# A change to a kernel

A Trainium2 kernel in raw Bass. Each change is traced through the code before it is run; then its result is given, and at the end why.

## The inputs

From the reference program:

~~~python
kernel_name = 'mk_seq_postln_d1_jaxref_r4_f3a9bd'
_drawn_inputs = setup_inputs
def setup_inputs(seed: int=0):
    np.random.seed(seed)
    _w = jnp.asarray
    def _L0_attn_setup():
        import jax, jax.numpy as jnp
        import numpy as np
        B, L, D = (2, 512, 256)
        H = 16
        DH = D // H
        def rope_tables(seq_len, dim):
            inv_freq = 1.0 / 10000.0 ** (jnp.arange(0, dim, 2, dtype=jnp.float32) / dim)
            t = jnp.arange(seq_len, dtype=jnp.float32)
            freqs = jnp.outer(t, inv_freq)
            emb = jnp.concatenate([freqs, freqs], -1)
            return (jnp.cos(emb), jnp.sin(emb))
        def rotate_half(x):
            x1, x2 = (x[..., :x.shape[-1] // 2], x[..., x.shape[-1] // 2:])
            return jnp.concatenate([-x2, x1], axis=-1)
        key = jax.random.key(seed)
        k1, k2, k3 = jax.random.split(key, 3)
        x = jax.random.normal(k1, (B, L, D), dtype=jnp.float32)
        Wqkv = jax.random.normal(k2, (D, 3 * D), dtype=jnp.float32) / np.sqrt(D)
        Wo = jax.random.normal(k3, (D, D), dtype=jnp.float32) / np.sqrt(D)
        return {'x': x, 'Wqkv': Wqkv, 'Wo': Wo}
    _L0_attn_in = _L0_attn_setup()
    def _L0_ffn_setup():
        import jax, jax.numpy as jnp
        import numpy as np
        D, H, O, E, TOPK = (256, 1024, 256, 8, 2)
        B, S = (4, 256)
        key = jax.random.key(seed)
        ks = jax.random.split(key, 12)
        std = 0.02
        return {'hidden_states': jax.random.normal(ks[0], (B, S, D), dtype=jnp.float32), 'norm_weight': jnp.ones((D,), dtype=jnp.float32), 'router_w': jax.random.normal(ks[1], (E, D), dtype=jnp.float32) * std, 'sw1': jax.random.normal(ks[2], (D, H), dtype=jnp.float32) * (1.0 / np.sqrt(D)), 'sb1': jnp.zeros((H,), dtype=jnp.float32), 'sw2': jax.random.normal(ks[3], (H, O), dtype=jnp.float32) * (1.0 / np.sqrt(H)), 'sb2': jnp.zeros((O,), dtype=jnp.float32), 'ew1': jax.random.normal(ks[4], (E, D, H), dtype=jnp.float32) * (1.0 / np.sqrt(D)), 'eb1': jnp.zeros((E, H), dtype=jnp.float32), 'ew2': jax.random.normal(ks[5], (E, H, O), dtype=jnp.float32) * (1.0 / np.sqrt(H)), 'eb2': jnp.zeros((E, O), dtype=jnp.float32)}
    _L0_ffn_in = _L0_ffn_setup()
    _d = {'L0_attn_x': _L0_attn_in['x'], 'L0_attn_Wqkv': _L0_attn_in['Wqkv'], 'L0_attn_Wo': _L0_attn_in['Wo'], 'L0_ffn_norm_weight': _L0_ffn_in['norm_weight'], 'L0_ffn_router_w': _L0_ffn_in['router_w'], 'L0_ffn_sw1': _L0_ffn_in['sw1'], 'L0_ffn_sb1': _L0_ffn_in['sb1'], 'L0_ffn_sw2': _L0_ffn_in['sw2'], 'L0_ffn_sb2': _L0_ffn_in['sb2'], 'L0_ffn_ew1': _L0_ffn_in['ew1'], 'L0_ffn_eb1': _L0_ffn_in['eb1'], 'L0_ffn_ew2': _L0_ffn_in['ew2'], 'L0_ffn_eb2': _L0_ffn_in['eb2']}
    _x0 = _d['L0_attn_x']
    _d['L0_attn_x'] = jax.random.normal(jax.random.fold_in(jax.random.key(seed), 1), (8, 512, 256), dtype=_x0.dtype)
    del _x0
    return _d
def setup_inputs(seed=0):
    import zlib
    import numpy as np
    out = dict(_drawn_inputs(seed))
    spreads = {'L0_ffn_norm_weight': (1.0, 0.2),
     'L0_ffn_sb1': (0.0, 0.1),
     'L0_ffn_sb2': (0.0, 0.1),
     'L0_ffn_eb1': (0.0, 0.1),
     'L0_ffn_eb2': (0.0, 0.1)}
    factors = {}
    for name, (base, spread) in spreads.items():
        noise = np.random.default_rng([zlib.crc32(name.encode()), seed]).standard_normal(out[name].shape)
        drawn = base * np.exp(spread * noise) if base else spread * noise
        out[name] = jnp.asarray(drawn.astype(out[name].dtype))
    for name, factor in factors.items():
        out[name] = (out[name] * factor).astype(out[name].dtype)
    return out
~~~

## The kernel

This version passes the check below. Parts that the changes do not touch are left out, as marked.

~~~python
from contextlib import ExitStack
import concourse.bass as bass
from concourse import mybir
import numpy as np
F32 = mybir.dt.float32
F32R = mybir.dt.float32r
BF16 = mybir.dt.bfloat16
U32 = mybir.dt.uint32
I32 = mybir.dt.int32
ALU = mybir.AluOpType
ACT = mybir.ActivationFunctionType
AX_X = mybir.AxisListType.X
P = 128
class Steps:
    def __init__(self, nc, ctx, tag):
        self.nc, self.ctx, self.tag = nc, ctx, tag
    def sb(self, name, shape, dt):
        return self.ctx.enter_context(self.nc.sbuf_tensor(f"{self.tag}_{name}", shape, dt))
    def ps(self, name, shape, dt):
        return self.ctx.enter_context(self.nc.psum_tensor(f"{self.tag}_{name}", shape, dt))
    def sem(self, name):
        return self.ctx.enter_context(self.nc.semaphore(f"{self.tag}_{name}"))
def attention(nc, xT, Wqkv, rope_cos, rope_sin, attn_out, slots_x):
    D, T = xT.shape
    DH, L = rope_cos.shape[2], P * rope_cos.shape[1]
    H = D // DH
    B = T // L
    NT = L // P
    DC = D // P
    G = 4
    HG = H // G
    U = G * NT
    NG = B * HG
    TERMS = 6
    KR = TERMS * DH
    SCALE = float(DH) ** -0.5
# ... lines 37 to 47 left out
    RING = 4
    PR = 8
    assert NT == HG and NG % BODY == 0 and U == 16
    Q_PIECES, K_PIECES = (1, 1, 1, 2, 2, 3), (1, 2, 3, 1, 2, 1)
    assert len(Q_PIECES) == len(K_PIECES) == TERMS
    with ExitStack() as ctx:
        a = Steps(nc, ctx, "att")
        w = a.sb("w", [P, DC, 3 * D], F32)
        cos = a.sb("cos", [P, NT, DH], F32)
        sin = a.sb("sin", [P, NT, DH], F32)
        xt = a.sb("xt", [P, 2, DC, L], F32)
        wh = a.sb("wh", [P, DC, 3 * D], F32R)
        wl = a.sb("wl", [P, DC, 3 * D], F32R)
        xh = a.sb("xh", [P, 2, DC, L], F32R)
        xl = a.sb("xl", [P, 2, DC, L], F32R)
        zero = a.sb("zero", [P, 2048], F32)
# ... lines 64 to 66 left out
        qk = a.sb("qk", [P, RING, G, 2, L], BF16)
        V = a.sb("V", [P, 2, NT, H, 32], F32)
        prob = a.sb("prob", [P, PR, L], F32)
        mx = a.sb("mx", [P, 2, U], F32)
        mrest = a.sb("mrest", [P, U], F32)
        mstk = a.sb("mstk", [P, U, 32], BF16)
# ... lines 73 to 76 left out
        oT = a.sb("oT", [P, L], F32)
        rden = a.sb("rden", [P, U], F32)
        ob = a.sb("ob", [P, 2, NT, D], F32)
        psA = [a.ps(f"psA{i}", [P, L], F32) for i in range(3)]
        A_BANK = [0, 1, 2] * 5 + [1]
        psB = [a.ps(f"psB{i}", [P, L], F32) for i in range(2)]
        psV = a.ps("psV", [P, L], F32)
        psT = a.ps("psT", [P, 2, L], BF16)
        psX = a.ps("psX", [P, 512], F32)
        psXt = psX[:, :].bitcast(BF16)
        s_w = a.sem("w_loaded")
        s_x = [a.sem(f"x_loaded{i}") for i in range(2)]
        s_wh, s_wl = a.sem("w_hi"), a.sem("w_lo")
        s_xh, s_xl = a.sem("x_hi"), a.sem("x_lo")
        s_const = a.sem("constants")
        s_init = a.sem("init")
        s_zero = a.sem("slots_zeroed")
        s_amm = a.sem("score_rows")
# ... lines 95 to 119 left out
        def at(it, v, per_group):
            return v if it is None else v + it * (per_group * BODY)
        def wait(eng, it, s, v, per_group):
            if it is None and v <= 0:
                return
            assert v > 0, (v, s)
            eng.wait_ge(s, at(it, v, per_group))
        def groups(eng, period, after_loop=None):
            for p in range(-QK_LEAD, HEAD):
                period(p, None)
            with eng.Fori(0, PASSES) as it:
                for p in range(HEAD, HEAD + BODY):
                    period(p, it)
            if after_loop is not None:
# ... lines 134 to 138 left out
        def heads_of(t):
            return t[:, :].rearrange("p (h d) -> p h d", d=DH)
        def terms(stack, b, t):
            return stack[:, b % 2, t].rearrange("p i h (m d) -> p (i h) m d", d=DH)
        block = ctx.enter_context(nc.Block())
        @block.sync
        def _(sp):
# ... lines 146 to 156 stand in the diff
                    sp.dma_start(xt[:, k, :, :], x_seq[bass.ds(2 + k + i * 2, 1)].rearrange("o p c l -> p (o c) l")).then_inc(s_x[k], 16)
                    sp.wait_ge(s_onrm, HG * (k + 1) + i * (2 * HG))
                    sp.dma_start(out_seq[bass.ds(k + i * 2, 1)].rearrange("o p t d -> p (o t) d"), ob[:, k, :, :]).then_inc(s_ost[k], 16)
            for k in range(2):
                sp.wait_ge(s_onrm, HG * (B - 1 + k))
# ... lines 162 to 167 stand in the diff
                lambda: pool.memset(ident[:, :], 0.0),
                lambda: pool.affine_select(out=ident[:, :], in_=ident[:, :], compare_op=ALU.not_equal, fill=1.0,
                                           base=0, pattern=[[-1, P]], channel_multiplier=1),
                lambda: pool.memset(identf[:, :], 0.0),
# ... lines 172 to 186 stand in the diff
                pool.tensor_tensor(xl[:, b % 2], xt[:, b % 2], xh[:, b % 2].bitcast(F32), ALU.subtract).then_inc(s_xl, 1)
            def period(p, it):
                tile = p + QK_LEAD
# ... lines 190 to 196 left out
                pool.tensor_tensor(heads_of(r1), heads_of(rr), st[:, :, 0, :], ALU.subtract).then_inc(s_r1, 1)
                wait(pool, it, s_p2, tile + 1, 1)
                pool.tensor_tensor(st[:, 0:H, 5, :], heads_of(r1)[:, 0:H], st[:, 0:H, 4, :], ALU.subtract).then_inc(s_p3, 1)
                wait(pool, it, s_p3, tile + 1, 1)
# ... lines 201 to 215 stand in the diff
                if qt == 0:
                    wait(pe, it, s_tev, h + 1, G)
                back = next(d for d in range(1, U) if A_BANK[(n - d) % U] == A_BANK[n % U])
                wait(pe, it, s_max, n - back + 1, U)
                r = qk[0:KR, g % RING, h % G]
                pe.matmul(psA[A_BANK[n % U]][:, :], r[:, 0, qt * P:(qt + 1) * P], r[:, 1, :], start=True, stop=True).then_inc(s_amm, 1)
            def score_cols(n, it):
                g, u = n // U, n % U
                kt, j = u // G, u % G
                if u % 2 == 0 and u < G:
                    wait(pe, it, s_mev, 2 * g + 1 + u // 2, 2)
                wait(pe, it, s_exp, n - 1, U)
                r = qk[:, g % RING, j]
                pe.matmul(psB[n % 2][:, :], r[:, 1, kt * P:(kt + 1) * P], r[:, 0, :], start=True, stop=True).then_inc(s_bmm, 1)
            def turn_head(h, half, it):
                g, b = h // G, h // H
                if half == 0:
# ... lines 233 to 238 stand in the diff
                    m.then_inc(s_tmm, 1)
            QK, OUT, VALUE, MAX0, MAX1 = range(5)
            def take_psX(p, use, it):
                if it is not None:
# ... lines 243 to 249 left out
            def turn_max(g, half, it):
# ... lines 251 to 253 left out
                for k in range(U // 2):
                    m = pe.transpose(psXt[96:128, k * P:(k + 1) * P], mstk[:, half * (U // 2) + k, :], ident[:, :])
                m.then_inc(s_mtr, 1)
            def add_pv(g, kt, it):
# ... lines 258 to 262 left out
                n = g * U + kt * G
                wait(pe, it, s_exp, n + G, U)
                for j in range(G):
                    m = pe.matmul(psV[32 * j:32 * j + 32, :], V[:, b % 2, kt, hg * G + j, :], prob[:, (n + j) % PR, :],
# ... lines 267 to 274 left out
            def project(tile, c, it, value):
                b, t = tile // NT, tile % NT
                if c == 0:
                    take_psX(tile - (V_LEAD if value else QK_LEAD), VALUE if value else QK, it)
                    if t == 0 and not value:
                        pe.wait_ge(s_xl, b + 1 if it is None else b + 1 + it * 2)
                o, cols = (psX[:, 0:D], slice(2 * D, 3 * D)) if value else (psX[:, :], slice(0, 2 * D))
                rows = slice(t * P, (t + 1) * P)
                pe.matmul(o, xh[:, b % 2, c, rows], wh[:, c, cols], start=(c == 0), stop=False)
                pe.matmul(o, xh[:, b % 2, c, rows], wl[:, c, cols], start=False, stop=False)
                m = pe.matmul(o, xl[:, b % 2, c, rows], wh[:, c, cols], start=False, stop=(c == DC - 1))
                if c == DC - 1:
                    m.then_inc(s_vmm if value else s_qmm, 1)
            def period(p, it):
                for u in range(U):
# ... lines 290 to 295 left out
                    if valid(k // 4, NG * G) and k % 4 < 2:
                        turn_head(k // 4, k % 4, it)
                    if u % G == ADD_PV and valid(n - ADD_PV - G, NG * U):
                        add_pv((n - ADD_PV - G) // U, ((n - ADD_PV - G) % U) // G, it)
# ... lines 300 to 310 left out
        def _(act):
            def exps(n, it):
                wait(act, it, s_bmm, n + 1, U)
                if n % G == 0:
                    wait(act, it, s_pv, n // G + 1 - PR // G, NT)
                act.activation(prob[:, n % PR, :], psB[n % 2][:, :], ACT.Exp, scale=SCALE).then_inc(s_exp, 1)
            def copy_head(h, it):
                g = h // G
                wait(act, it, s_tmm, h + 1, G)
                act.activation(qk[0:KR, g % RING, h % G, :, :], psT[0:KR, :, :], ACT.Copy).then_inc(s_tev, 1)
            def copy_out(g, it):
                wait(act, it, s_pv, NT * (g + 1), NT)
                act.activation(oT[:, :], psV[:, :], ACT.Copy).then_inc(s_oev, 1)
            def copy_v(tile, it):
# ... lines 325 to 328 left out
                act.activation(V[:, b % 2, t, :, 0:DH], psX[:, 0:D].rearrange("p (h d) -> p h d", d=DH), ACT.Copy).then_inc(s_vev, 1)
            def spread(tile, it):
                b, t = tile // NT, tile % NT
                q, k = (stack[:, b % 2, t, i].rearrange("p h (m d) -> p h m d", d=DH) for i in range(2))
                wait(act, it, s_qsp, tile + 1, 1)
                act.activation(q[:, :, 1:3, :], q[:, :, 0:1, :].to_broadcast([P, H, 2, DH]), ACT.Copy)
                act.activation(k[:, :, 3:6:2, :], k[:, :, 0:1, :].to_broadcast([P, H, 2, DH]), ACT.Copy)
                act.activation(q[:, :, 3, :], q[:, :, 4, :], ACT.Copy)
                act.activation(k[:, :, 1, :], k[:, :, 4, :], ACT.Copy).then_inc(s_stk, 1)
            def x_hi(b, it):
                v = 16 * (b // 2 + 1)
                act.wait_ge(s_x[b % 2], v if it is None else v + it * 16)
                wait(act, it, s_vmm, NT * (b - 1), 1)
                act.activation(xh[:, b % 2], xt[:, b % 2], ACT.Copy).then_inc(s_xh, 1)
# ... lines 343 to 348 stand in the diff
                    if u == SPLIT_X and (p + QK_LEAD + 1) % NT == 0 and valid(p + QK_LEAD + 1, NT * B):
                        x_hi((p + QK_LEAD + 1) // NT, it)
                    if valid(n, NG * U):
                        exps(n, it)
                    k = n + T_LEAD
                    if valid(k // 4, NG * G) and k % 4 == 2:
# ... lines 355 to 363 left out
        def _(dve):
            LINKS = 4
            done = [0]
            def link(ins):
                ins.then_inc(s_dve, 1)
                done[0] += 1
            def linked(it, back=0):
                wait(dve, it, s_dve, done[0] - back, LINKS)
# ... lines 372 to 375 left out
            def split_max(g, k, it):
                m = mx[:, g % 2, :]
                if k == 0:
                    wait(dve, it, s_max, U * (g + 1), U)
                    wait(dve, it, s_mtr, 2 * g, 2)
                    link(dve.tensor_scalar(mstk[:, :, 0], m, -1.0, None, ALU.mult))
                elif k == 1:
                    linked(it)
                    link(dve.scalar_tensor_tensor(mrest[:, :], m, -1.0, mstk[:, :, 0], ALU.mult, ALU.subtract))
                elif k == 2:
                    linked(it)
                    link(dve.tensor_copy(mstk[:, :, 1], mrest[:, :]))
                else:
                    linked(it)
                    dve.tensor_tensor(mstk[:, :, 2], mrest[:, :], mstk[:, :, 1], ALU.subtract).then_inc(s_msp, 1)
            def copy_max(g, half, it):
                wait(dve, it, s_mtr, 2 * g + half + 1, 2)
                dve.tensor_copy(qk[96:128, g % RING, 2 * half:2 * half + 2, 0, :],
                                psXt[96:128, :].rearrange("p (j l) -> p j l", l=L)).then_inc(s_mev, 1)
            def norm_out(g, k, it):
                b, hg = g // HG, g % HG
                o = psX[:, :].rearrange("p (n c) -> p n c", c=32)
                if k == 0:
                    wait(dve, it, s_otr, g + 1, 1)
                    link(dve.reciprocal(rden[:, :], o[:, :, DH]))
                else:
                    linked(it)
                    if hg == 0:
                        v = 16 * (b // 2)
                        if it is not None:
# ... lines 406 to 408 left out
                    dve.tensor_tensor(ob[:, b % 2, :, hg * G * DH:(hg + 1) * G * DH].rearrange("p t (j d) -> p t j d", d=DH),
                                      o[:, :, 0:DH].rearrange("p (t j) d -> p t j d", j=G),
                                      rden[:, :].rearrange("p (t j) -> p t j", j=G).unsqueeze(3).to_broadcast([P, NT, G, DH]),
                                      ALU.mult).then_inc(s_onrm, 1)
            def rope(tile, k, it):
                b, t = tile // NT, tile % NT
                x, half = heads_of(psX), DH // 2
                def table(tb, c0, c1):
                    return tb[:, t, c0:c1].unsqueeze(1).to_broadcast([P, 2 * H, c1 - c0])
                if k == 0:
                    wait(dve, it, s_qmm, tile + 1, 1)
                    wait(dve, it, s_rr, tile, 1)
                    dve.tensor_tensor(heads_of(rc), x, table(cos, 0, DH), ALU.mult)
                elif k == 1:
                    dve.tensor_tensor(heads_of(rs)[:, :, 0:half], x[:, :, half:], table(sin, 0, half), ALU.mult)
                else:
                    dve.tensor_tensor(heads_of(rs)[:, :, half:], x[:, :, 0:half], table(sin, half, DH), ALU.mult).then_inc(s_qrd, 1)
            def piece_1(tile, it):
                b, t = tile // NT, tile % NT
                wait(dve, it, s_rr, tile + 1, 1)
                if t == 0:
                    wait(dve, it, s_tmm, H * (b - 1), G)
                dve.tensor_copy(terms(stack, b, t)[:, :, 0, :], heads_of(rr)).then_inc(s_p1, 1)
            def piece_2(tile, it):
# ... lines 433 to 444 stand in the diff
                    n = p * U + u
                    if u == COPY_MAX[1] % U and valid(p, NG):
                        copy_max(p, 1, it)
                    if u == COPY_MAX[0] and valid(p + 1, NG):
# ... lines 449 to 466 left out
def norm_and_route(nc, x, attn, Wo, norm_w, router_wT, sw1, sb1c, sw2, sb2, rows, m):
    T, D = x.shape
    DC, NT = D // P, 4
    E = router_wT.shape[1]
    NB = T // (NT * P)
    TILES = NB * NT
    SWP = DC * sw1.shape[1] // 512
    SPLIT_FROM = 6
    with ExitStack() as ctx:
# ... lines 476 to 494 left out
        s_w = a.sem("weights")
# ... lines 496 to 518 left out
        def _(sp):
            sp.dma_start(wo[:, :, :], Wo.rearrange("(c p) n -> p c n", p=P)).then_inc(s_w, 16)
            sp.dma_start(rw[:, :, :], router_wT.rearrange("(c p) e -> p c e", p=P)).then_inc(s_w, 16)
            sp.dma_start(nw[:, :], norm_w.partition_broadcast(P)).then_inc(s_w, 16)
# ... lines 523 to 537 left out
        def _(pool):
            for k, step in enumerate((
                lambda: pool.memset(ident[:, :], 0.0),
                lambda: pool.affine_select(out=ident[:, :], in_=ident[:, :], compare_op=ALU.not_equal, fill=1.0,
                                           base=0, pattern=[[-1, P]], channel_multiplier=1),
# ... lines 543 to 547 left out
            pool.wait_ge(s_w, 48)
            pool.wait_ge(s_sw, 64)
            for i in range(TILES):
                pool.wait_ge(s_x1, i + 1)
                pool.tensor_tensor(rows[:, i, :], m.acc[:, i, :], nw[:, :], ALU.mult).then_inc(s_xw, 1)
                if SPLIT_FROM - 5 <= i < SPLIT_FROM - 5 + 4 * SWP and (i - SPLIT_FROM + 5) % 2 == 0:
                    q = (i - SPLIT_FROM + 5) // 2
                    pool.wait_ge(s_swh, q + 1)
                    pool.tensor_tensor(m.sw_lo[q // SWP][:, q % SWP, :], sw[q // SWP][:, q % SWP, :],
                                       m.sw_hi[q // SWP][:, q % SWP, :].bitcast(F32), ALU.subtract).then_inc(s_swl, 1)
# ... lines 558 to 563 left out
        def _(pe):
            pe.wait_ge(s_id, 2)
            pe.wait_ge(s_w, 48)
# ... lines 567 to 605 left out
        def _(act):
            act.wait_ge(s_id, 4)
            for slot in range(SLOTS):
                turn, dev, rms, scale, norm, route = stages(slot, (0, 2, 3, 5, 6, 7))
                if turn is not None:
# ... lines 611 to 614 left out
                    act.activation(aT[:, i % 2, :], psT[i % 2][:, 0:D], ACT.Copy).then_inc(s_tcp, 1)
                if SPLIT_FROM <= slot < SPLIT_FROM + 4 * SWP and (slot - SPLIT_FROM) % 2 == 0:
                    q = (slot - SPLIT_FROM) // 2
                    act.wait_ge(s_sw, 64)
                    act.activation(m.sw_hi[q // SWP][:, q % SWP, :], sw[q // SWP][:, q % SWP, :], ACT.Copy).then_inc(s_swh, 1)
                if dev is not None:
                    i = dev
                    act.wait_ge(s_var, i + 1)
                    act.activation(sd[:, i % 4, 0:1], mv[:, i % 4, 1:2], ACT.Sqrt, bias=eps[:, 0:1]).then_inc(s_sd, 1)
                if rms is not None:
                    i = rms
                    act.wait_ge(s_ms, i + 1)
                    act.activation(sd[:, i % 4, 2:3], ms[:, i % 4, :], ACT.Sqrt, bias=eps[:, 1:2]).then_inc(s_rms, 1)
                if scale is not None:
# ... lines 629 to 631 left out
                    act.activation(rows[:, i, :], rows[:, i, :], ACT.Identity, scale=sd[:, i % 4, 3:4]).then_inc(s_row, 1)
                if norm is not None:
                    i = norm
                    act.wait_ge(s_ntr, i + 1)
                    act.activation(m.rowsT[:, :, i * P:(i + 1) * P], psN[i % 2][:, 0:D].rearrange("p (c q) -> p c q", c=DC),
                                   ACT.Copy).then_inc(s_ncp, 1)
                if route is not None:
                    i = route
                    act.wait_ge(s_log, i + 1)
                    act.activation(m.logits[:, i, :], psL[i % 2][:, 0:E], ACT.Copy).then_inc(s_lcp, 1)
        @block.vector
        def _(dve):
            done = [0]
            def link(ins):
                ins.then_inc(s_dve, 1)
                done[0] += 1
                dve.wait_ge(s_dve, done[0])
            dve.wait_ge(s_w, 48)
            for slot in range(SLOTS):
                proj, dev, rms = stages(slot, (1, 3, 4))
                if dev is not None:
# ... lines 653 to 655 left out
                    dve.tensor_scalar(m.acc[:, i, :], y[:, i % 4, :], mv[:, i % 4, 0:1], sd[:, i % 4, 1:2],
                                      ALU.subtract, ALU.mult).then_inc(s_x1, 1)
# ... lines 658 to 673 left out
class Nth:
    def __init__(self, k, it=None, base=0):
        self.k, self.it, self.base = k, it, base
# ... lines 677 to 684 left out
    def wait(self, eng, s, per, off):
        v = per * self.k + off
        if self.it is None:
            if v > 0:
                eng.wait_ge(s, v)
        else:
            assert v + 2 * per > 0
            eng.wait_ge(s, v + self.it * (2 * per))
class Shared:
    def __init__(self, a, m, first, buffers=1):
        self.m, self.first, self.buffers = m, first, buffers
        self.DC, self.D = m.rowsT.shape[1], m.acc.shape[2]
        self.HC = m.sb1.shape[1]
        self.BL = 2 * P
        self.xh = a.sb("xh", [P, 2, self.DC, self.BL], F32R)
        self.xl = a.sb("xl", [P, 2, self.DC, self.BL], F32R)
# ... lines 701 to 715 left out
    def rows_hi(self, act, n):
        n.wait(act, self.up_done, self.HC, -self.HC)
        act.activation(self.xh[:, n.parity], self.rows_of(n), ACT.Copy).then_inc(self.rows_hi_ready, 1)
    def rows_lo(self, dve, n):
        n.wait(dve, self.rows_hi_ready, 1, 1)
        dve.tensor_tensor(self.xl[:, n.parity], self.rows_of(n), self.xh[:, n.parity].bitcast(F32),
                          ALU.subtract).then_inc(self.rows_lo_ready, 1)
# ... lines 723 to 733 left out
    def relu(self, act, n, h):
# ... lines 735 to 738 left out
        act.activation(self.hidden_of(n)[0][:, h, :], src, ACT.Relu, bias=self.m.sb1[:, h:h + 1]).then_inc(self.hi_ready, 1)
    def hidden_lo(self, eng, n, h):
        n.wait(eng, self.hi_ready, self.HC, h + 1)
        hh, hl = self.hidden_of(n)
        eng.tensor_tensor(hl[:, h, :], self.h32[:, h % 4, :], hh[:, h, :].bitcast(F32),
                          ALU.subtract).then_inc(self.lo_ready, 1)
    def down(self, pe, n, part=0, parts=1):
# ... lines 746 to 750 left out
        for step in range(part * steps, (part + 1) * steps):
# ... lines 752 to 754 left out
            ps, rows = self.psD[n.parity][:, r, :], slice(r * P, (r + 1) * P)
# ... lines 756 to 764 left out
def shared_and_dispatch(nc, tri, marks, slots_x, rows, m):
    TILES, E = m.logits.shape[1], m.logits.shape[2]
# ... lines 767 to 769 left out
    LT = m.list_tile
    NL = m.tile_expert.shape[1]
    MOST = TILES * P // LT
    with ExitStack() as ctx:
# ... lines 774 to 789 left out
        base = a.sb("base", [P, E], F32)
# ... lines 791 to 801 left out
        s_slot = a.sem("slots")
# ... lines 803 to 814 left out
        def run(eng, blocks):
            for n in range(POOLED):
                blocks(Nth(n))
            with eng.Fori(1, NB // 2 - 1) as it:
                for k in range(2):
                    blocks(Nth(k, it))
            for n in range(NB - 2, NB):
                blocks(Nth(n))
# ... lines 823 to 845 left out
        def _(dve):
            done = [0]
            def link(ins):
                ins.then_inc(s_dve, 1)
                done[0] += 1
                dve.wait_ge(s_dve, done[0])
            def over_experts(v):
                return v.unsqueeze(2).to_broadcast([P, TILES, E])
            def over_tiles(v):
                return v.unsqueeze(1).to_broadcast([P, TILES, E])
# ... lines 856 to 861 left out
            def choose():
# ... lines 863 to 873 left out
                link(dve.tensor_tensor(m.gate[:, :, :], top[:, :, :], den[:, :].unsqueeze(1).to_broadcast([P, 2, TILES]), ALU.mult))
            def place():
# ... lines 876 to 879 left out
                link(dve.tensor_tensor(over[:, :, :], cum[:, :, TILES - 1:TILES].to_broadcast([P, E, MOST]),
                                       thr.unsqueeze(1).to_broadcast([P, E, MOST]), ALU.is_gt))
                link(dve.reduce_sum(nb[:, :], over[:, :, :], AX_X))
                link(dve.tensor_tensor_scan(cb[:, :], first[:, 0:E], nb[:, :], 0.0, ALU.mult, ALU.add))
                link(dve.tensor_tensor(base[:, :], cb[:, :], nb[:, :], ALU.subtract))
                link(dve.tensor_scalar(base[:, :], base[:, :], float(LT), None, ALU.mult))
                link(dve.tensor_tensor(cum[:, :, :], cum[:, :, :], tot[:, :, :], ALU.subtract))
                link(dve.tensor_tensor(pos[:, :, :], psR[:, 0:TILES * E].rearrange("p (t e) -> p t e", e=E),
                                       cum[:, :, :].rearrange("p e t -> p t e"), ALU.add))
                link(dve.tensor_tensor(pos[:, :, :], pos[:, :, :], over_tiles(base[:, :]), ALU.add))
# ... lines 890 to 893 left out
                link(dve.tensor_tensor(past[:, :, :], idx.unsqueeze(2).to_broadcast([P, NL, E]),
                                       cb[:, :].unsqueeze(1).to_broadcast([P, NL, E]), ALU.is_ge))
# ... lines 896 to 898 left out
            def add_bias(part):
                some = m.acc[:, part * TILES // 16:(part + 1) * TILES // 16, :]
                link(dve.tensor_tensor(some, some, m.sb2[:, :].unsqueeze(1).to_broadcast([P, TILES // 16, m.sb2.shape[1]]), ALU.add))
# ... lines 902 to 916 left out
            with dve.Fori(1, NB // 2 - 1) as it:
# ... lines 918 to 923 left out
        def _(pool):
# ... lines 925 to 928 left out
            for i in range(TILES):
                for k in range(2):
                    pool.indirect_dma_start(slots_x, bass.IndirectOffsetOnAxis(ap=m.slot[:, k, i:i + 1], axis=0),
                                            rows[:, i, :], None).then_inc(s_sc, 16)
            pool.wait_ge(s_sc, 16 * 2 * TILES)
def experts(nc, slots_x, ew1, eb1c, ew2, eb2, slots_y, m):
    E, D, HID = ew1.shape
    DC, HC = D // P, HID // P
    LT = m.list_tile
    NL = m.tile_expert.shape[1]
# ... lines 939 to 945 stand in the diff
        w1 = a.sb("w1", [P, 2, DC, HID], F32)
        w2 = a.sb("w2", [P, 2, HC, D], F32)
        b1 = a.sb("b1", [P, 2, HC], F32)
# ... lines 949 to 953 left out
        xs = a.sb("xs", [P, 2, RT, D], F32)
        xh = a.sb("xh", [P, 2, DC, LT], F32R)
        xl = a.sb("xl", [P, 2, DC, LT], F32R)
        h32 = a.sb("h32", [P, 4, LT], F32)
        hh = a.sb("hh", [P, HC, LT], F32R)
        hl = a.sb("hl", [P, HC, LT], F32R)
        ys = a.sb("ys", [P, 2, RT, D], F32)
        psT = a.ps("psT", [P, 512], F32)
        psU = [a.ps(f"psU{i}", [P, 512], F32) for i in range(4)]
        psD = [a.ps(f"psD{i}", [P, 512], F32) for i in range(RT)]
# ... lines 964 to 968 left out
        s_xh, s_xl = a.sem("rows_hi"), a.sem("rows_lo")
# ... lines 970 to 976 left out
        s_st = [a.sem(f"stored{i}") for i in range(2)]
        x_tile = slots_x.rearrange("(n r p) d -> n p r d", r=RT, p=P)
        y_tile = slots_y.rearrange("(n r p) d -> n p r d", r=RT, p=P)
# ... lines 980 to 983 left out
        class Tile:
            def __init__(self, k, it, base=0):
                self.k, self.it, self.base = k, it, base
                self.j = k + 2 * base if it is None else k + 2 * base + it * 2
                self.first = it is None and base == 0
            def wait(self, eng, s, per_tile, off):
                v = per_tile * (self.k + 2 * self.base) + off
                if self.it is None:
                    if v > 0:
                        eng.wait_ge(s, v)
                else:
                    assert v + 2 * per_tile > 0
                    eng.wait_ge(s, v + self.it * (2 * per_tile))
            def wait_pair(self, eng, s, per_use, off):
                v = per_use * self.base + off
                if self.it is None:
                    if v > 0:
# ... lines 1001 to 1017 stand in the diff
            return Tile(0, t.it, t.base + 1)
        block = ctx.enter_context(nc.Block())
        @block.sync
        def _(sp):
            def tile(t):
                k, j = t.k, t.j
                e = sp.value_load(m.tile_expert[0:1, bass.ds(j, 1)], min_val=0, max_val=E - 1)
                t.wait(sp, s_tr, 1, -1)
                sp.dma_start(xs[:, k], x_tile[bass.ds(j, 1)].rearrange("o p r d -> p (o r) d")).then_inc(s_x[k], 16)
                t.wait(sp, s_w1l, WP, -WP)
                sp.dma_start(w1[:, k], ew1[bass.ds(e, 1)].rearrange("o (c p) h -> p (o c) h", p=P)).then_inc(s_w1[k], 16)
                t.wait(sp, s_rel, HC, -HC)
                sp.dma_start(b1[:, k, :], eb1c[bass.ds(e, 1)].rearrange("o p h -> p (o h)")).then_inc(s_w1[k], 16)
                t.wait(sp, s_w2l, WP, -WP)
# ... lines 1032 to 1038 stand in the diff
            pool.wait_ge(s_id, 1)
            pool.affine_select(out=ident[:, :], in_=ident[:, :], compare_op=ALU.not_equal, fill=1.0,
                               base=0, pattern=[[-1, P]], channel_multiplier=1).then_inc(s_id, 1)
            def store(k, j):
                pool.dma_start(y_tile[bass.ds(j, 1)].rearrange("o p r d -> p (o r) d"), ys[:, k]).then_inc(s_st[k], 16)
            def tile(t):
                for q in range(WP):
                    t.wait(pool, s_w2h, WP, q + 1)
                    pool.tensor_tensor(w2_piece(w2l, q), w2_piece(w2[:, t.k], q), w2_piece(w2h, q).bitcast(F32),
# ... lines 1048 to 1056 stand in the diff
            def turn(t):
                t.wait_pair(pe, s_x, 16, 16)
                t.wait(pe, s_xl, 1, 0)
                for r in range(RT):
                    for c in range(DC):
                        ins = pe.transpose(psT[:, c * LT + r * P:c * LT + (r + 1) * P], xs[:, t.k, r, c * P:(c + 1) * P], ident[:, :])
                ins.then_inc(s_tr, 1)
            def tile(t):
                k = t.k
                t.wait(pe, s_xl, 1, 1)
                for h in range(HC):
                    if h % HP == 0:
                        t.wait(pe, s_w1l, WP, h // HP + 1)
                    t.wait(pe, s_rel, HC, h - 3)
                    ps, cols = psU[h % 4][:, 0:LT], slice(h * P, (h + 1) * P)
                    for c in range(DC):
                        pe.matmul(ps, w1h[:, c, cols], xh[:, k, c, :], start=(c == 0), stop=False)
                        pe.matmul(ps, w1h[:, c, cols], xl[:, k, c, :], start=False, stop=False)
                        ins = pe.matmul(ps, w1l[:, c, cols], xh[:, k, c, :], start=False, stop=(c == DC - 1))
                    ins.then_inc(s_up, 1)
                if not is_last(t):
                    turn(after(t))
                for r in range(RT):
                    t.wait(pe, s_y, RT, r - 1)
                    for h in range(HC):
                        if r == 0:
                            t.wait(pe, s_hl, HC, h + 1)
                            if h % HP == 0:
                                t.wait(pe, s_w2l, WP, h // HP + 1)
                        ps, rows = psD[r][:, 0:D], slice(r * P, (r + 1) * P)
                        pe.matmul(ps, hh[:, h, rows], w2h[:, h, :], start=(h == 0), stop=False)
                        pe.matmul(ps, hh[:, h, rows], w2l[:, h, :], start=False, stop=False)
# ... lines 1089 to 1095 stand in the diff
                t.wait(act, s_tr, 1, 1)
                t.wait(act, s_up, HC, -HC)
                act.activation(xh[:, t.k], psT[:, :].rearrange("p (c r) -> p c r", c=DC), ACT.Copy).then_inc(s_xh, 1)
            def w1_hi(t, q):
# ... lines 1100 to 1102 left out
                act.activation(w1_piece(w1h, q), w1_piece(w1[:, t.k], q), ACT.Copy).then_inc(s_w1h, 1)
            def w2_hi(t, q):
                if q == 0:
                    t.wait_pair(act, s_w2, 32, 32)
                    t.wait(act, s_dn, RT, 0)
                act.activation(w2_piece(w2h, q), w2_piece(w2[:, t.k], q), ACT.Copy).then_inc(s_w2h, 1)
            def relu(t, h):
                t.wait(act, s_up, HC, h + 1)
                t.wait(act, s_hl, HC, h - 3)
                act.activation(h32[:, h % 4, :], psU[h % 4][:, 0:LT], ACT.Relu, bias=b1[:, t.k, h:h + 1]).then_inc(s_rel, 1)
            def tile(t):
                for h in range(HC):
                    relu(t, h)
                    if h % 2 == 0:
                        w2_hi(t, h // 2)
                if not is_last(t):
                    rows_hi(after(t))
                    for q in range(WP):
                        w1_hi(after(t), q)
# ... lines 1122 to 1128 stand in the diff
                t.wait(dve, s_xh, 1, 1)
                dve.tensor_tensor(xl[:, t.k], psT[:, :].rearrange("p (c r) -> p c r", c=DC), xh[:, t.k].bitcast(F32),
                                  ALU.subtract).then_inc(s_xl, 1)
            def w1_lo(t, q):
                t.wait(dve, s_w1h, WP, q + 1)
                dve.tensor_tensor(w1_piece(w1l, q), w1_piece(w1[:, t.k], q), w1_piece(w1h, q).bitcast(F32),
                                  ALU.subtract).then_inc(s_w1l, 1)
# ... lines 1136 to 1138 left out
            def split_hidden_lo(t, h):
                t.wait(dve, s_hh, HC, h + 1)
                dve.tensor_tensor(hl[:, h, :], h32[:, h % 4, :], hh[:, h, :].bitcast(F32), ALU.subtract).then_inc(s_hl, 1)
            def output(t, r):
                if r == 0:
                    t.wait_pair(dve, s_w2, 32, 32)
                    t.wait_pair(dve, s_st, 16, 0)
                t.wait(dve, s_dn, RT, r + 1)
                dve.tensor_tensor(ys[:, t.k, r, :], psD[r][:, 0:D], b2[:, t.k, :], ALU.add).then_inc(s_y, 1)
            def tile(t):
                for h in range(HC):
                    split_hidden(t, h)
                    split_hidden_lo(t, h)
                if not is_last(t):
                    rows_lo(after(t))
                    w1_lo(after(t), 0)
                    w1_lo(after(t), 1)
                output(t, 0)
                if not is_last(t):
                    w1_lo(after(t), 2)
                    w1_lo(after(t), 3)
                output(t, 1)
# ... lines 1161 to 1167 stand in the diff
    R, RG = 8, 8
    NB = TILES // 2 - m.early_blocks
    with ExitStack() as ctx:
        a = Steps(nc, ctx, "out")
# ... lines 1172 to 1186 left out
        s_st = [a.sem(f"stored{i}") for i in range(R)]
# ... lines 1188 to 1200 left out
            def link(ins):
                ins.then_inc(s_dve, 1)
                done[0] += 1
                dve.wait_ge(s_dve, done[0])
# ... lines 1205 to 1242 left out
        def _(act):
            shared.rows_hi(act, Nth(0))
            act.wait_ge(s_eps, 1)
            for slot in range(TILES + 3):
# ... lines 1247 to 1252 left out
                if 1 <= slot <= TILES:
                    i = slot - 1
                    act.wait_ge(s_var, i + 1)
                    act.activation(sd[:, i % R, 0:1], mv[:, i % R, 1:2], ACT.Sqrt, bias=eps[:, 0:1]).then_inc(s_sd, 1)
                if slot >= 3:
# ... lines 1258 to 1260 left out
                    if j >= R:
                        act.wait_ge(s_st[r], 16 * (j // R))
                    act.activation(o[:, r, :], y[:, r, :], ACT.Identity, bias=sd[:, r, 2:3], scale=sd[:, r, 1:2]).then_inc(s_o, 1)
        @block.sync
        def _(sp):
            for i in range(TILES):
                sp.wait_ge(s_o, i + 1)
                sp.dma_start(out[i * P:(i + 1) * P, :], o[:, i % R, :]).then_inc(s_st[i % R], 16)
            for r in range(R):
                sp.wait_ge(s_st[r], 16 * (TILES // R))
class Carried:
    def __init__(self, nc, ctx, T, D, E, HID, list_tile):
# ... lines 1273 to 1279 stand in the diff
        self.sw_hi = [a.sb(f"sw{i + 1}_hi", [P, D // P * HID // 512, 512], F32R) for i in range(2)]
        self.sw_lo = [a.sb(f"sw{i + 1}_lo", [P, D // P * HID // 512, 512], F32R) for i in range(2)]
        for i, cols in enumerate((HID, D)):
# ... lines 1283 to 1297 left out
        self.tile_expert = a.sb("tile_expert", [P, lists], I32)
def layer(nc, x, xT, Wqkv, rope_cos, rope_sin, Wo, norm_w, router_wT, sw1, sb1c, sw2, sb2,
          ew1, eb1c, ew2, eb2, tri, marks, out):
# ... lines 1301 to 1307 stand in the diff
    attention(nc, xT, Wqkv, rope_cos, rope_sin, attn, slots_x)
    with ExitStack() as ctx:
        m = Carried(nc, ctx, T, D, E, sw1.shape[1], LT)
        with nc.sbuf_tensor("all_rows", [P, T // P, D], F32) as rows:
            norm_and_route(nc, x, attn, Wo, norm_w, router_wT, sw1, sb1c, sw2, sb2, rows, m)
            shared_and_dispatch(nc, tri, marks, slots_x, rows, m)
        experts(nc, slots_x, ew1, eb1c, ew2, eb2, slots_y, m)
        combine(nc, slots_y, out, m)
def kernel(L0_attn_x, L0_attn_Wqkv, L0_attn_Wo, L0_ffn_norm_weight, L0_ffn_router_w, L0_ffn_sw1, L0_ffn_sb1,
# ... lines 1317 to 1320 left out
    B, L, D = x.shape
    T = B * L
    x2 = np.ascontiguousarray(x.reshape(T, D))
    E, _, HID = L0_ffn_ew1.shape
    DH, LT = 16, 256
    inv = (1.0 / np.float32(10000.0) ** (np.arange(0, DH, 2, dtype=np.float32) / np.float32(DH))).astype(np.float32)
    angles = np.outer(np.arange(L, dtype=np.float32), inv).astype(np.float32)
    angles = np.concatenate([angles, angles], -1)
    signs = np.where(np.arange(DH) < DH // 2, -1.0, 1.0).astype(np.float32)
# ... lines 1330 to 1336 stand in the diff
    marks = np.ascontiguousarray(np.broadcast_to(marks, (P, marks.size)))
    arrays = {
        "x": x2,
        "xT": np.ascontiguousarray(x2.T),
        "Wqkv": np.asarray(L0_attn_Wqkv),
        "rope_cos": by_tile(np.cos(angles)),
        "rope_sin": by_tile(np.sin(angles) * signs),
        "Wo": np.asarray(L0_attn_Wo),
        "norm_w": np.asarray(L0_ffn_norm_weight),
        "router_wT": np.ascontiguousarray(np.asarray(L0_ffn_router_w).T),
        "sw1": np.asarray(L0_ffn_sw1),
        "sb1c": np.ascontiguousarray(np.asarray(L0_ffn_sb1).reshape(HID // P, P).T),
# ... lines 1349 to 1358 left out
    args = [nc.dram_tensor(n, v.shape, mybir.dt.from_np(v.dtype), kind="ExternalInput").ap() for n, v in arrays.items()]
    out = nc.dram_tensor("out", (T, D), F32, kind="ExternalOutput").ap()
    layer(nc, *args, out)
    r = run_bass_kernel_spmd(nc, [arrays], core_ids=[0])
    return r.results[0]["out"].reshape(B, L, D)
~~~

## The check

Each version is built for the chip and then run in the instruction-level simulator with its race detector on. The run must end, and the outputs must be finite and agree with the reference within bounds. A version can fail by a data race, a semaphore race, a deadlock, NaN or inf, wrong values, a read of memory that it has not written, or a refusal by the build. The simulator fills memory that was never written with NaN and refuses most reads of bytes that still belong to an earlier tile.

## Change 1, to the kernel above

~~~diff
--- before.py
+++ after.py
@@ -146,11 +146,17 @@
             x_seq = xT.rearrange("(c p) (b l) -> b p c l", p=P, l=L)
             out_seq = attn_out.rearrange("(b t p) d -> b p t d", t=NT, p=P)
             sp.dma_start(w[:, :, :], Wqkv.rearrange("(c p) n -> p c n", p=P)).then_inc(s_w, 16)
-            sp.wait_ge(s_w, 16)
             sp.dma_start(xt[:, 0, :, :], x_seq[0]).then_inc(s_x[0], 16)
             sp.dma_start(cos[:, :, :], rope_cos).then_inc(s_w, 16)
             sp.dma_start(sin[:, :, :], rope_sin).then_inc(s_w, 16)
             sp.dma_start(xt[:, 1, :, :], x_seq[1]).then_inc(s_x[1], 16)
+            sp.wait_ge(s_init, 5)
+            slots = slots_x.rearrange("(p r) d -> p (r d)", p=P)
+            zeroed = 0
+            for c in range(0, slots.shape[1], zero.shape[1]):
+                n = min(zero.shape[1], slots.shape[1] - c)
+                sp.dma_start(slots[:, c:c + n], zero[:, 0:n]).then_inc(s_zero, 16)
+                zeroed += 16
             with sp.Fori(0, B // 2 - 1) as i:
                 for k in range(2):
                     sp.wait_ge(s_xl, k + 1 + i * 2)
@@ -162,6 +168,7 @@
                 sp.dma_start(out_seq[B - 2 + k], ob[:, k, :, :]).then_inc(s_ost[k], 16)
             for k in range(2):
                 sp.wait_ge(s_ost[k], 16 * (B // 2))
+            sp.wait_ge(s_zero, zeroed)
         @block.gpsimd
         def _(pool):
             for k, step in enumerate((
@@ -172,15 +179,12 @@
                 lambda: pool.affine_select(out=identf[:, :], in_=identf[:, :], compare_op=ALU.not_equal, fill=1.0,
                                            base=0, pattern=[[-1, P]], channel_multiplier=1),
                 lambda: pool.memset(zero[:, :], 0.0),
+                lambda: pool.memset(V[:, :, :, :, DH + 1:], 0.0),
+                lambda: pool.memset(V[:, :, :, :, DH:DH + 1], 1.0),
+                lambda: pool.memset(mstk[:, :, :], 0.0),
             )):
                 step().then_inc(s_init, 1)
                 pool.wait_ge(s_init, k + 1)
-            rows = slots_x.shape[0] // P
-            slots = slots_x.rearrange("(p r) d -> p (r d)", p=P)
-            n = 0
-            for c in range(0, rows * D, 2048):
-                pool.dma_start(slots[:, c:c + 2048], zero[:, :]).then_inc(s_zero, 16)
-                n += 16
             def x_lo(b, it):
                 v = b + 1
                 pool.wait_ge(s_xh, v if it is None else v + it * 2)
@@ -201,15 +205,9 @@
                 pool.tensor_tensor(st[:, H:, 2, :], heads_of(r1)[:, H:], st[:, H:, 4, :], ALU.subtract).then_inc(s_qsp, 1)
                 if t == NT - 1 and valid(tile + 1, NT * B):
                     x_lo(b + 1, it)
-            pool.wait_ge(s_wh, 1)
-            pool.tensor_tensor(wl[:, :, :], w[:, :, :], wh[:, :, :].bitcast(F32), ALU.subtract).then_inc(s_wl, 1)
-            x_lo(0, None)
             groups(pool, period)
-            pool.wait_ge(s_zero, n)
         @block.tensor
         def _(pe):
-            pe.wait_ge(s_init, 4)
-            pe.wait_ge(s_const, 1)
             pe.wait_ge(s_wl, 1)
             def score_rows(n, it):
                 g, h, qt = n // U, n // NT, n % NT
@@ -233,6 +231,9 @@
                     wait(pe, it, s_tev, h, G)
                     if h % H == 0:
                         wait(pe, it, s_stk, NT * (b + 1), 1)
+                    if it is None and h == 0:
+                        pe.wait_ge(s_init, 8)
+                        pe.wait_ge(s_const, 2)
                 for t in range(NT):
                     m = pe.transpose(psT[0:KR, half, t * P:(t + 1) * P], stack[:, b % 2, t, half, h % H, :], ident[:, :])
                 if half == 1:
@@ -343,6 +344,10 @@
             act.wait_ge(s_w, 16)
             act.activation(wh[:, :, :], w[:, :, :], ACT.Copy).then_inc(s_wh, 1)
             x_hi(0, None)
+            act.wait_ge(s_init, 5)
+            act.wait_ge(s_const, 1)
+            act.activation(qk[96:99, :, :, 1, :], zero[96:99, 0:L].unsqueeze(1).unsqueeze(1).to_broadcast([3, RING, G, L]),
+                           ACT.Copy, bias=1.0).then_inc(s_const, 1)
             def period(p, it):
                 for u in range(U):
                     n = p * U + u
@@ -433,12 +438,12 @@
                 b, t = tile // NT, tile % NT
                 wait(dve, it, s_r1, tile + 1, 1)
                 dve.tensor_copy(terms(stack, b, t)[:, :, 4, :], heads_of(r1)).then_inc(s_p2, 1)
-            link(dve.memset(qk[96:128, :, :, 1, :], 0.0))
-            dve.memset(V[:, :, :, :, DH + 1:], 0.0)
-            dve.memset(V[:, :, :, :, DH:DH + 1], 1.0)
-            link(dve.memset(mstk[:, :, :], 0.0))
-            linked(None)
-            dve.memset(qk[96:99, :, :, 1, :], 1.0).then_inc(s_const, 1)
+            dve.memset(qk[96:128, :, :, 1, :], 0.0).then_inc(s_const, 1)
+            dve.wait_ge(s_wh, 1)
+            dve.tensor_tensor(wl[:, :, :], w[:, :, :], wh[:, :, :].bitcast(F32), ALU.subtract).then_inc(s_wl, 1)
+            dve.wait_ge(s_xh, 1)
+            dve.tensor_tensor(xl[:, 0], xt[:, 0], xh[:, 0].bitcast(F32), ALU.subtract).then_inc(s_xl, 1)
+            dve.wait_ge(s_init, 8)
             dve.wait_ge(s_w, 48)
             def period(p, it):
                 for u in range(U):
@@ -939,7 +944,7 @@
     RT = LT // P
     WP = 4
     HP = HC // WP
-    assert NL % 2 == 0 and RT * D == 512 and RT == 2
+    assert NL % 2 == 1 and RT * D == 512 and RT == 2
     with ExitStack() as ctx:
         a = Steps(nc, ctx, "exp")
         ident = a.sb("ident", [P, P], F32)
@@ -1001,17 +1006,15 @@
                         eng.wait_ge(s[self.k], v)
                 else:
                     eng.wait_ge(s[self.k], v + self.it * per_use)
-        def run(eng, tile, peel_last):
+        def run(eng, tile):
             for k in range(2):
                 tile(Tile(k, None))
-            with eng.Fori(1, NL // 2 - (1 if peel_last else 0)) as it:
+            with eng.Fori(1, NL // 2) as it:
                 for k in range(2):
                     tile(Tile(k, it))
-            if peel_last:
-                for k in range(2):
-                    tile(Tile(k, None, NL // 2 - 1))
+            tile(Tile(0, None, NL // 2))
         def is_last(t):
-            return t.it is None and t.base > 0 and t.k == 1
+            return t.it is None and t.base == NL // 2
         def after(t):
             if t.k == 0:
                 return Tile(1, t.it, t.base)
@@ -1032,7 +1035,7 @@
                 sp.dma_start(w2[:, k], ew2[bass.ds(e, 1)].rearrange("o (c p) d -> p (o c) d", p=P)).then_inc(s_w2[k], 16)
                 t.wait(sp, s_y, RT, -RT)
                 sp.dma_start(b2[:, k, :], eb2[bass.ds(e, 1), :].to_broadcast([P, D])).then_inc(s_w2[k], 16)
-            run(sp, tile, False)
+            run(sp, tile)
         @block.gpsimd
         def _(pool):
             pool.memset(ident[:, :], 0.0).then_inc(s_id, 1)
@@ -1048,9 +1051,9 @@
                                        ALU.subtract).then_inc(s_w2l, 1)
                 t.wait(pool, s_y, RT, RT)
                 store(t.k, t.j)
-            run(pool, tile, False)
+            run(pool, tile)
             for k in range(2):
-                pool.wait_ge(s_st[k], 16 * (NL // 2))
+                pool.wait_ge(s_st[k], 16 * ((NL + 1 - k) // 2))
         @block.tensor
         def _(pe):
             pe.wait_ge(s_id, 2)
@@ -1089,7 +1092,7 @@
                         ins = pe.matmul(ps, hl[:, h, rows], w2h[:, h, :], start=False, stop=(h == HC - 1))
                     ins.then_inc(s_dn, 1)
             turn(Tile(0, None))
-            run(pe, tile, True)
+            run(pe, tile)
         @block.scalar
         def _(act):
             def rows_hi(t):
@@ -1122,7 +1125,7 @@
             rows_hi(Tile(0, None))
             for q in range(WP):
                 w1_hi(Tile(0, None), q)
-            run(act, tile, True)
+            run(act, tile)
         @block.vector
         def _(dve):
             def rows_lo(t):
@@ -1161,7 +1164,7 @@
             rows_lo(Tile(0, None))
             for q in range(WP):
                 w1_lo(Tile(0, None), q)
-            run(dve, tile, True)
+            run(dve, tile)
 def combine(nc, slots_y, out, m):
     T, D = out.shape
     TILES = T // P
@@ -1273,7 +1276,7 @@
         a = Steps(nc, ctx, "all")
         n = T // P
         self.list_tile = list_tile
-        lists = 2 * T // list_tile + E
+        lists = (2 * T + E * (list_tile - 1)) // list_tile
         self.early_blocks = EARLY_BLOCKS
         self.acc = a.sb("acc", [P, n, D], F32)
         self.rowsT = a.sb("rowsT", [P, D // P, T], F32)
@@ -1301,7 +1304,7 @@
     T, D = x.shape
     E = ew1.shape[0]
     LT = 256
-    slots = 2 * T + E * LT
+    slots = (2 * T + E * (LT - 1)) // LT * LT
     attn = nc.dram_tensor("attn_rows", (T, D), F32, kind="Internal").ap()
     slots_x = nc.dram_tensor("slots_x", (slots, D), F32, kind="Internal").ap()
     slots_y = nc.dram_tensor("slots_y", (slots, D), F32, kind="Internal").ap()
@@ -1330,7 +1333,7 @@
     def by_tile(t):
         return np.ascontiguousarray(t.astype(np.float32).reshape(L // P, P, DH).transpose(1, 0, 2))
     tri = np.triu(np.ones((P, P), np.float32), 1)
-    lists = 2 * T // LT + E
+    lists = (2 * T + E * (LT - 1)) // LT
     marks = np.concatenate([
         np.arange(E, 0, -1), LT * np.arange(T // LT), np.arange(lists), np.arange(T // P) > 0,
     ]).astype(np.float32)
~~~

### Trace

1. Hunks, in order.
 - Sync, start: drops `sp.wait_ge(s_w, 16)` between the load of `w` and the loads of `xt[0]`, `cos`, `sin`; adds a wait on `s_init` 5 and the zeroing DMAs into `slots_x` (`s_zero`).
 - Sync, end: `sp.wait_ge(s_zero, zeroed)`.
 - Pool: gains three init steps (`V` tail, `V` ones column, `mstk`); loses the zeroing DMAs, the `wl` split, `x_lo(0)` and the final wait.
 - PE: the opening waits on `s_init` 4 and `s_const` 1 go; `turn_head` gets `s_init` 8 and `s_const` 2 at head 0.
 - ACT: writes 1.0 into `qk[96:99, :, :, 1, :]` from `zero` with bias 1.0 and increments `s_const`.
 - DVE: memset of `qk[96:128]` on `s_const`, then `wl` and `xl[:, 0]`; then `s_init` 8.
 - Experts: odd `NL`, with a new `run`, `is_last` and final `s_st` counts.
 - Carried, layer, kernel: list and slot counts by a tighter formula.

2. Sync start. Increments of `s_w`: `w` 16, `cos` 16, `sin` 16, total 48. Waits on it: `act.wait_ge(s_w, 16)` before `act.activation(wh[:, :, :], w[:, :, :], ACT.Copy)`, and `dve.wait_ge(s_w, 48)`. Before the change, `cos` and `sin` were not issued until `w` had brought the count to 16, so 16 could mean only `w`. Now the issue order is `w`, `xt[0]`, `cos`, `sin`, with nothing between them. Question: can 16 be reached without `w` complete?

3. The Trainium skill's DMA page says that a DMA's 16 increments come from engines that finish independently, that completion is not FIFO per issuing engine, and that two DMAs in flight on one semaphore let a threshold pass on a mixture of their increments. For example, 10 from `w` and 6 from `cos` make 16 while 6 shares of `w` are still moving. `w` is `[128, 2, 768]` in fp32, 6144 bytes per partition. `cos` is `[128, 4, 16]`, 256 bytes per partition, so its shares are short. Does another wait stand between? ACT's only other printed one is `x_hi`'s `s_x[0]`, which comes after the `wh` copy and concerns `xt`. DVE's `s_wh` hangs on that very copy. Sync's next wait is `sp.wait_ge(s_init, 5)`, placed after all these loads and set by Pool memsets. Nothing orders the `cos` and `sin` increments after the wait on 16. The wait can be met by different increments, and the `wh` copy may read `w` early.

4. Zeroing on Sync. T is 4096, so slots = (8192 + 2040) // 256 * 256 = 9984. Viewed as 128 partitions, that is 78 * 256 = 19968 columns. Chunks of 2048 give nine full ones and a last of 1536, which `min` handles. `zero` is init step 5, and Sync waits for 5. All ten DMAs share `s_zero`, but the only wait is for the full 160. This closes.

5. Init steps. Pool runs eight, each incrementing `s_init` by one and waited for. ACT reads `zero` after `s_init` 5. PE reads `ident` first in `turn_head`, after 8. `V` columns DH onward are written by step 7, before any `add_pv`. `copy_v` writes only 0:DH, so it does not overlap. DVE waits for 8 before it touches `mstk`. Closed by `pe.wait_ge(s_init, 8)` and `dve.wait_ge(s_init, 8)`.

6. `s_const`. DVE's memset raises it to 1, ACT waits for 1 and raises it to 2, and PE waits for 2 at head 0. The two increments are ordered through ACT's wait. The region `qk[96:99, ..., 1]` is written inside `qk[96:128, ..., 1]` only after that wait. `copy_head` writes partitions 0 to 95 and `copy_max` index 0, so neither overlaps. The operand starts at partition 96, a quadrant start; the source broadcast is 3 by 4 by 4 by 512 and matches the output. An immediate bias is one of ACTIVATE's inputs. No fault is shown here.

7. Moved splits. `s_xl` is now raised by DVE for sequence 0 and by Pool's `x_lo` for the rest. Can Pool's increment meet the wait for 1? `x_lo(1)` runs after tile 3 of Pool's period, where Pool has waited on `s_p2`; DVE raises `s_p2` only after its queue has passed the `xl[:, 0]` work. PE's projection, which feeds tile 0 of the rope, also waits for `s_xl` 1. The order holds. `wl` is read by PE only after `pe.wait_ge(s_wl, 1)`. DVE waits for `s_xh` 1, which ACT raises in `x_hi(0, None)` before ACT's wait on `s_const`; DVE has already issued that memset. No cycle.

8. DVE's link counter. Two starting `link` calls and the `linked(None)` go together. `done` starts at 0, and each `linked` waits for counts made in the same trace. The offset simply shifts by two. Closed by `done[0] += 1` in `link`.

9. Experts. `NL` = 10232 // 256 = 39. Tiles 0 and 1 are peeled; the loop `Fori(1, 19)` runs 18 trips for tiles 2 to 37; `Tile(0, None, 19)` is tile 38. In the last trip `after` of k = 1 is `Tile(0, it, 1)`, j = 2 + 36 = 38. `is_last` holds only for base 19. `wait_pair` for tile 38 asks 16 * 19 + 16 = 320 of `s_x[0]`, and slot 0 has had 20 loads. The store guard asks 304, which is 19 earlier stores. Final waits: (40 // 2) * 16 = 320 and (39 // 2) * 16 = 304, matching 20 and 19 stores. Closes.

10. List bound. The sum over eight experts of ceil(c / 256) with total 8192 is at most floor((8192 + 8 * 255) / 256) = 39, so the tighter arrays still hold every list. How `idx` is sliced from `marks` is left out; `lists` and slots agree in all three printed formulas. Buffers only shrink.

11. Weighing. Expert indexing, the init waits and the two-engine `s_xl` all close. What remains is step 3: `act.wait_ge(s_w, 16)` with three DMAs in flight on `s_w`. It stands at the very start of attention, before any other suspect place, and holds on every schedule as an ambiguous wait, although stale data is only possible. The early read of `w` is its consequence, so the race detector is forecast to stop at the semaphore itself.

Verdict before the run: it fails with a semaphore race (chance of passing: 10 in 100).

### Result

The version failed with a semaphore race.

~~~text
SemaphoreRace: Activation (I-3509) waits for semaphore $100 att_w_loaded >= 16, which can be met by SP (I-52) (incremented it to 16) and also by SP (I-55) (incremented it to 48): on hardware the wait may pass after either.
~~~

## Trying a fix

Step 3 found this fault: the message's Activation wait is `act.wait_ge(s_w, 16)`; SP I-52 and I-55, reaching 16 and 48, are likely the `w` and `sin` loads. `s_w` must count `w` alone, while a second semaphore counts both tables to 32, with Sync's early issue kept.

~~~diff
--- before.py
+++ after.py
@@ -86,4 +86,5 @@
         psXt = psX[:, :].bitcast(BF16)
         s_w = a.sem("w_loaded")
+        s_tables = a.sem("tables_loaded")
         s_x = [a.sem(f"x_loaded{i}") for i in range(2)]
         s_wh, s_wl = a.sem("w_hi"), a.sem("w_lo")
@@ -148,6 +149,6 @@
             sp.dma_start(w[:, :, :], Wqkv.rearrange("(c p) n -> p c n", p=P)).then_inc(s_w, 16)
             sp.dma_start(xt[:, 0, :, :], x_seq[0]).then_inc(s_x[0], 16)
-            sp.dma_start(cos[:, :, :], rope_cos).then_inc(s_w, 16)
-            sp.dma_start(sin[:, :, :], rope_sin).then_inc(s_w, 16)
+            sp.dma_start(cos[:, :, :], rope_cos).then_inc(s_tables, 16)
+            sp.dma_start(sin[:, :, :], rope_sin).then_inc(s_tables, 16)
             sp.dma_start(xt[:, 1, :, :], x_seq[1]).then_inc(s_x[1], 16)
             sp.wait_ge(s_init, 5)
@@ -445,5 +446,5 @@
             dve.tensor_tensor(xl[:, 0], xt[:, 0], xh[:, 0].bitcast(F32), ALU.subtract).then_inc(s_xl, 1)
             dve.wait_ge(s_init, 8)
-            dve.wait_ge(s_w, 48)
+            dve.wait_ge(s_tables, 32)
             def period(p, it):
                 for u in range(U):
~~~

Only the `w` load can now raise `s_w`, so ACT's wait for 16 has one meaning. DVE waits for 32, the full total of `cos` and `sin`, and reaches `w` through `s_wh`. One more semaphore is needed, and a left-out wait on `s_w` above 16 would hang. The first stop may have hidden a fault in the moved splits, the `s_const` chain or the odd tile count, but their printed counts close, so a pass is likely. Chance of passing: 85 in 100.

The patched version passed the check.

The pass confirms that `s_w` and `s_tables` each have one unambiguous threshold in the simulator; the patched version was not run on a chip. The patch cures the fault and gives up no overlap, at the price of one semaphore. Waiting for `s_w` 16 just before the `cos` load would also do, but would hold both table loads back behind `w`. No left-out wait on `s_w` above 16 blocked the run.

## Why change 1 failed

Among DMAs that share a semaphore, an increment that a wait does not count is safe only when it is ordered after the wait, or after the increments that the wait counted. The race detector's message applies this rule. Before the change, `sp.wait_ge(s_w, 16)` supplied the second order: `cos` and `sin` were issued only after the 16 of `w`.

A chip would be exposed too: the Trainium skill's DMA page reports stale reads on trn2 with a shared semaphore, and here ACT could copy `w` before it has all landed (not run).

The trace in hindsight. The trace's forecast was right. Step 3 decided it, by finding no wait that separates the `cos` and `sin` increments from the wait on 16.

Two phrases in step 3 are false. "ACT's only other printed one is `x_hi`'s `s_x[0]`": `act.wait_ge(s_init, 5)`, `act.wait_ge(s_const, 1)` and others are printed too, all after the `wh` copy. "set by Pool memsets": the first five init steps are three memsets and two `affine_select`s.

The recounts of steps 4, 9 and 10 hold: 9984 slots, ten DMAs, 39 tiles, waits 320 and 304. Step 10 left the `idx` slice of `marks` open. The patched version keeps the changes of steps 4 to 10 and passes with them together, which speaks for them in the simulator only and proves none of them alone.

To carry over. When a wait between DMAs that share a semaphore is removed, list every DMA then in flight on it and check each threshold against their total. A threshold below the total is safe only if each increment that it leaves out is ordered after the wait, or after the increments that the wait counts.
